# A change to a kernel

A Trainium2 kernel in Tile for eight cores. Each change is traced through the code before it is run; then its result is given, and at the end why.

## The inputs

From the reference program:

~~~python
kernel_name = 'mk_recurrent_d1_jaxref_r4_25e84b'
~~~

The reference program's inputs, by name, type and shape, before any split over the cores:

~~~text
L0_attn_hidden_states: bfloat16 [4, 512, 1024]
L0_attn_in_proj_w: bfloat16 [10304, 1024]
L0_attn_conv_weight: bfloat16 [6144, 4]
L0_attn_conv_bias: bfloat16 [6144]
L0_attn_dt_bias: bfloat16 [64]
L0_attn_A_log: bfloat16 [64]
L0_attn_D: bfloat16 [64]
L0_attn_norm_weight: bfloat16 [4096]
L0_attn_out_proj_w: bfloat16 [1024, 4096]
L0_ffn_W_res: bfloat16 [16, 1024]
L0_ffn_W_pre: bfloat16 [4, 1024]
L0_ffn_W_post: bfloat16 [4, 1024]
L0_ffn_H_res_base: bfloat16 [4, 4]
L0_ffn_H_pre_base: bfloat16 [4]
L0_ffn_H_post_base: bfloat16 [4]
L0_ffn_gate: bfloat16 [1]
L0_ffn_W_branch: bfloat16 [256, 256]
~~~

## The kernel

This version passes the check below. Parts that the changes do not touch are left out, as marked.

~~~python
import concourse.bass as bass
from concourse import mybir
from concourse.kernels.custom_comms.mesh import (
    tile_mesh_allgather_device,
    tile_mesh_alltoall_device,
)
BF = mybir.dt.bfloat16
F16 = mybir.dt.float16
F32 = mybir.dt.float32
AF = mybir.ActivationFunctionType
ALU = mybir.AluOpType
AX = mybir.AxisListType
GROUPS = [list(range(8))]
NB = 4
NC = 4
NT = NB * NC
def input_shard_spec():
    return {}
def kernel(tc, ins, outs):
    nc = tc.nc
    x_d = ins["L0_attn_hidden_states"][:, :, :].flatten_outer_dims()
    win = ins["L0_attn_in_proj_w"]
# ... lines 23 to 27 left out
    nw_d = ins["L0_attn_norm_weight"]
# ... lines 29 to 33 left out
    pid = nc.partition_id()
    ch = pid // 2
    dh = pid % 2
    ds = bass.ds
    from contextlib import ExitStack
    es = ExitStack()
    with es, nc.allow_low_precision(reason="bf16 matmul operands"), nc.allow_non_contiguous_dma(reason="small parameter loads"):
        cp = es.enter_context(tc.sbuf_pool(name="const", bufs=1))
        wk = es.enter_context(tc.sbuf_pool(name="work", bufs=2))
        ps = es.enter_context(tc.psum_pool(name="ps", bufs=1))
        early_stack = ExitStack()
        ep = early_stack.enter_context(tc.sbuf_pool(name="early", bufs=1))
        xr = ep.tile([128, NT, 1024], BF, name="xr")
        xTs = [cp.tile([128, 8, 512], BF, name=f"xT{b}") for b in range(NB)]
        wzT = cp.tile([128, 8, 512], BF, name="wzT")
        wxT = cp.tile([128, 8, 768], BF, name="wxT")
        w32T = cp.tile([128, 8, 32], BF, name="w32T")
        r2 = cp.tile([128, 4], F32, name="r2")
        mhalf = cp.tile([128, 4], F32, name="mhalf")
        nc.vector.memset(mhalf[:], -0.5)
        def bcast(ap_1d, n):
            return ap_1d.unsqueeze(0).to_broadcast([128, n])
        def load_w(dst, row0, n):
            for j in range(n):
                nc.sync.dma_start_transpose(out=dst[:, :, j * 128:(j + 1) * 128], in_=win[ds(row0 + j * 128, 128), :])
        rsa = cp.tile([128, NT], F32, name="rsa")
        mva = cp.tile([128, NT, 2], F32, name="mva")
        ves = {}
        def ln_stats(tt):
            src = xr[:, tt, :]
            st = wk.tile([128, 2, 6], F32, name="st", bufs=4)
            for i in range(2):
                nc.vector.bn_stats(out=st[:, i, :], in_=src[:, i * 512:(i + 1) * 512])
            mv, rs = mva[:, tt, :], rsa[:, tt:tt + 1]
            nc.vector.bn_aggr(out=mv, in_=st[:].rearrange("p a b -> p (a b)"))
            ve = wk.tile([128, 1], F32, name="ve", bufs=4)
            nc.vector.tensor_scalar(ve[:], mv[:, 1:2], 1e-5, None, ALU.add)
            nc.gpsimd.tensor_tensor(rs, ve[:], mhalf[:, 0:1], ALU.pow)
        ln_q = []
        def ln_pipe(tt):
            prev = ln_q.pop() if ln_q else None
            if tt is not None:
                st = wk.tile([128, 2, 6], F32, name="st", bufs=4)
# ... lines 77 to 83 left out
            if prev is not None:
                ve = wk.tile([128, 1], F32, name="ve", bufs=4)
                nc.vector.tensor_scalar(ve[:], mva[:, pt, 1:2], 1e-5, None, ALU.add)
                nc.gpsimd.tensor_tensor(rsa[:, pt:pt + 1], ve[:], mhalf[:, 0:1], ALU.pow)
        def ln_apply(tt):
            src, mv, rs = xr[:, tt, :], mva[:, tt, :], rsa[:, tt:tt + 1]
            nb = wk.tile([128, 1], F32, name="nb", bufs=4)
            nc.vector.scalar_tensor_tensor(nb[:], mv[:, 0:1], -1.0, rs, ALU.mult, ALU.mult)
            nc.scalar.activation(src, src, AF.Identity, bias=nb[:], scale=rs)
        def ln_trans(tt):
            tp = ps.tile([128, 8, 128], BF, name=("aux", "yd")[tt % 2], bufs=1)
            for k in range(8):
                nc.tensor.transpose(tp[:, k, :], xr[:, tt, k * 128:(k + 1) * 128], ident[:])
            for eng, k0 in ((nc.vector.tensor_copy, 0), (nc.scalar.copy, 4)):
                eng(xTs[0][:, k0:k0 + 4, tt * 128:(tt + 1) * 128], tp[:, k0:k0 + 4, :])
        def ln_out(tt):
            nc.sync.dma_start_transpose(out=xTs[tt // 4][:, :, tt % 4 * 128:(tt % 4 + 1) * 128], in_=xr[:, tt, :])
        hxs, hbs, szs = {}, {}, {}
        def silu2(dst, p, scale):
            th = wk.tile([128, 512], F32, name="th", bufs=2)
            nc.scalar.activation(th[:], p, AF.Tanh, scale=scale)
            nc.vector.scalar_tensor_tensor(dst, th[:], 1.0, p, ALU.add, ALU.mult)
        def proj_z(b, split=False):
            sz = wk.tile([128, 4, 512], BF, name="sz", bufs=3)
            szs[b] = sz
            for c in range(4):
                p = ps.tile([128, 512], F32, name="mm", bufs=3)
                for k in range(8):
                    nc.tensor.matmul(p[:], lhsT=xTs[b][:, k, c * 128:c * 128 + 128], rhs=wzT[:, k, :], start=(k == 0), stop=(k == 7))
                if split:
                    yield
                silu2(sz[:, c, :], p[:], 0.5)
                yield
        def proj_x(b):
            hb = wk.tile([128, 2, 515], BF, name="hb", bufs=2)
            hx = wk.tile([128, 4, 515], BF, name="hx", bufs=2)
            hbs[b] = hb
            nc.gpsimd.memset(hb[:, :, 0:3], 0.0)
            nc.gpsimd.memset(hx[:, :, 0:3], 0.0)
            for a in (4, 5, 0, 1, 2, 3):
                p = ps.tile([128, 512], F32, name="mm", bufs=3)
                for k in range(8):
                    nc.tensor.matmul(p[:], lhsT=wxT[:, k, a * 128:(a + 1) * 128], rhs=xTs[b][:, k, :], start=(k == 0), stop=(k == 7))
                nc.scalar.copy(hb[:, a - 4, 3:515] if a > 3 else hx[:, a, 3:515], p[:])
                if a == 3:
                    hxs[b] = hx
                yield
        h4s = {}
        def h4_part(m):
            h4 = wk.tile([128, 4, 4, 256], BF, name="h4", bufs=2)
            h4s[m] = h4
            hx = hxs[m // 2]
            for q in range(4):
                for k in range(4):
                    t0 = m % 2 * 256 + k
                    nc.sync.dma_start(out=h4[k * 32:(k + 1) * 32, :, q, :], in_=hx[q * 32:(q + 1) * 32, :, t0:t0 + 256])
        w32 = ep.tile([32, 1024], BF, name="w32")
        identf = cp.tile([128, 128], F32, name="identf")
        ident = cp.tile([128, 128], BF, name="ident")
        base_b = cp.tile([128, 24], BF, name="base_b")
        cwt = cp.tile([128, 2, 4], BF, name="cwt")
        w4 = cp.tile([128, 16], BF, name="w4")
        cb_bc = cp.tile([128, 2], BF, name="cb_bc")
        cb_row = cp.tile([1, 512], BF, name="cb_row")
        dtb_b = cp.tile([128, 8], BF, name="dtb_b")
        alog_b = cp.tile([128, 8], BF, name="alog_b")
        dD_b = cp.tile([128, 8], BF, name="dD_b")
        gate_b = cp.tile([128, 1], BF, name="gate_b")
        nw_c = cp.tile([128, 4], BF, name="nw_c")
        wb = cp.tile([128, 2, 256], BF, name="wb")
        onesf = cp.tile([128, 128], F32, name="onesf")
        upperf = cp.tile([128, 128], F32, name="upperf")
        ones1 = cp.tile([1, 128], BF, name="ones1")
        cwh = cp.tile([128, 8], BF, name="cwh")
        i32 = cp.tile([128, 32], BF, name="i32")
        w4h = cp.tile([128, 16], BF, name="w4h")
        wdiag = cp.tile([128, 16, 32], BF, name="wdiag")
        cdiag = cp.tile([128, 2, 4, 128], BF, name="cdiag")
        cbh = cp.tile([1, 512], BF, name="cbh")
        cbf = cp.tile([128, 2], F32, name="cbf")
        ddiag = cp.tile([128, 8, 128], BF, name="ddiag")
        nwf = cp.tile([128, 4], F32, name="nwf")
        dmask = cp.tile([128, 8], F32, name="dmask")
        cmask = cp.tile([128, 2], F32, name="cmask")
        gsel = cp.tile([128, 8], F32, name="gsel")
        glo = cp.tile([128, 2], F32, name="glo")
        dm16 = cp.tile([64, 8, 128], F16, name="dm16")
        lE = cp.tile([128, NT, 128], F16, name="lE")
        em = cp.tile([128, 128], F16, name="em")
        rEs = [cp.tile([128, 8, 128], F16, name=f"rE{i}") for i in range(2)]
        identb = lambda n: ident[:].unsqueeze(1).to_broadcast([128, n, 128])
        xnos = {}
        def cdiag_part(eng, lo, hi):
            eng.tensor_tensor(cdiag[:].rearrange("p a k c -> p (a k) c")[:, lo:hi, :], identb(hi - lo), cwh[:, lo:hi].unsqueeze(2).to_broadcast([128, hi - lo, 128]), ALU.mult)
        def small_loads():
            nc.gpsimd.dma_start(out=cwt[:, 0, :], in_=cw[ds(4096 + pid * 128, 128), :])
            yield
            nc.gpsimd.dma_start(out=cwt[:, 1, :], in_=cw[ds(5120 + pid * 128, 128), :])
            yield
            nc.gpsimd.dma_start(out=cb_bc[:, 0:1], in_=cb[ds(4096 + pid * 128, 128)].unsqueeze(1))
            yield
            nc.gpsimd.dma_start(out=cb_bc[:, 1:2], in_=cb[ds(5120 + pid * 128, 128)].unsqueeze(1))
# ... lines 186 to 191 left out
            yield
            nc.gpsimd.dma_start(out=base_b[:, 0:8], in_=bcast(hres[ds(dh * 2, 2), :].flatten(), 8))
            yield
            nc.gpsimd.dma_start(out=base_b[:, 8:16], in_=bcast(hres[ds(2 - dh * 2, 2), :].flatten(), 8))
            yield
            nc.gpsimd.dma_start(out=base_b[:, 16:20], in_=bcast(hpre[:], 4))
            yield
            nc.gpsimd.dma_start(out=base_b[:, 20:22], in_=bcast(hpost[ds(dh * 2, 2)], 2))
            yield
            nc.gpsimd.dma_start(out=base_b[:, 22:24], in_=bcast(hpost[ds(2 - dh * 2, 2)], 2))
            yield
            nc.gpsimd.dma_start(out=dD_b[:], in_=bcast(dD[ds(pid * 8, 8)], 8))
            yield
            nc.gpsimd.dma_start(out=gate_b[:], in_=bcast(gate_d[:], 1))
            yield
            nc.gpsimd.dma_start(out=nw_c[:], in_=nw_d[ds(pid * 512, 512)].rearrange("(a p) -> p a", p=128))
            yield
            nc.gpsimd.dma_start(out=wb[:], in_=wb_d[:, :].rearrange("(a p) c -> p a c", p=128))
            yield
        def pool_consts():
            nc.gpsimd.tensor_tensor(wdiag[:], i32[:].unsqueeze(1).to_broadcast([128, 16, 32]), w4h[:].unsqueeze(2).to_broadcast([128, 16, 32]), ALU.mult)
            yield
            for h in range(0, 8, 4):
                nc.gpsimd.tensor_tensor(ddiag[:, h:h + 4, :], identb(4), dD_b[:, h:h + 4].unsqueeze(2).to_broadcast([128, 4, 128]), ALU.mult)
                yield
            for h in range(0, 8, 4):
                nc.gpsimd.tensor_copy(dm16[:, h:h + 4, :], dmask[0:64, h:h + 4].unsqueeze(2).to_broadcast([64, 4, 128]))
                yield
            for q in range(1, NT, 3):
                nc.gpsimd.tensor_copy(lE[64:128, q:q + 3, :], lE[64:128, 0, :].unsqueeze(1).to_broadcast([64, 3, 128]))
                yield
            for rE in rEs:
                for h in range(0, 8, 4):
                    nc.gpsimd.tensor_copy(rE[64:128, h:h + 4, :], em[64:128, :].unsqueeze(1).to_broadcast([64, 4, 128]))
                    yield
        order = es.enter_context(ExitStack())
        order.enter_context(tc.manual_schedule(engines={mybir.EngineType.PE, mybir.EngineType.SP}))
        with tc.manual_schedule():
            for tt in range(4):
                nc.scalar.dma_start(out=xr[:, tt, :], in_=x_d[tt * 128:(tt + 1) * 128, :])
            load_w(wzT[:], pid * 512, 4)
            for tt in range(4, 8):
# ... lines 234 to 263 left out
            def one(g):
                return next(g, "end") != "end"
# ... lines 266 to 295 left out
            for tt in range(8, NT + 2):
# ... lines 297 to 301 left out
                if tt == 10:
                    nc.vector.tensor_scalar(cwh[:], cwt[:].rearrange("p a k -> p (a k)"), 0.5, None, ALU.mult)
                    cdiag_part(nc.vector, 0, 8)
                    nc.vector.tensor_reduce(i32[:], identf[:].rearrange("p (k c) -> p c k", k=4), AX.X, ALU.add)
                    nc.vector.tensor_scalar(w4h[:], w4[:], 0.5, None, ALU.mult)
                    nc.vector.tensor_scalar(cbh[:], cb_row[:], 0.5, None, ALU.mult)
                    nc.vector.tensor_scalar(cbf[:], cb_bc[:], 0.5, None, ALU.mult)
                if tt > 10:
                    one(consts)
                one(xg)
            nc.vector.tensor_scalar(nwf[:], nw_c[:], 0.5, None, ALU.mult)
            while one(xg):
                pass
        while one(consts):
            pass
        ecum = cp.tile([128, NT, 8], F32, name="ecum")
        dec = cp.tile([128, NT, 8], F32, name="dec")
        wvb = cp.tile([128, NT, 8], BF, name="wvb")
        V = cp.tile([64, 8, 128], F16, name="V")
        lgts = []
        def decays():
            dtp = ps.tile([128, NT, 32], F32, name="aux", bufs=1)
            for tt in range(NT):
                for k in range(8):
                    nc.tensor.matmul(dtp[:, tt, :], lhsT=xTs[tt // 4][:, k, tt % 4 * 128:(tt % 4 + 1) * 128], rhs=w32T[:, k, :], start=(k == 0), stop=(k == 7))
                if tt in (3, 7, 9, 11, 13, 15):
                    yield
            lgt = cp.tile([128, NT, 24], F32, name="lgt")
            nc.vector.tensor_copy(lgt[:], dtp[:, :, 0:24])
            lgts.append(lgt)
            yield
            negA = cp.tile([128, 8], F32, name="negA")
            nc.scalar.activation(negA[:], alog_b[:], AF.Exp)
            dtx = ep.tile([128, NT, 8], F32, name="dtx")
            nc.vector.tensor_tensor(dtx[:], dtp[:, :, 24:32], dtb_b[:].unsqueeze(1).to_broadcast([128, NT, 8]), ALU.add)
            dtv = ep.tile([128, NT, 8], F32, name="dtv")
            nc.scalar.activation(dtv[:], dtx[:], AF.Softplus)
            lnd = ep.tile([128, NT, 8], F32, name="lnd")
# ... lines 340 to 342 left out
            av = ep.tile([128, NT, 8], F32, name="av")
# ... lines 344 to 347 left out
            a4 = wk.tile([128, 8, 4, 16], F32, name="y", bufs=2)
            nc.vector.tensor_copy(a4[:], av[:].rearrange("p (q c) h -> p q (c h)", c=2).unsqueeze(2).to_broadcast([128, 8, 4, 16]))
            l4 = wk.tile([128, 8, 4, 16], F32, name="S", bufs=2)
            nc.gpsimd.memset(l4[:], 0.0)
            nc.vector.tensor_scalar(l4[:, :, 2:4, :], lnd[:].rearrange("p (q c) h -> p q (c h)", c=2).unsqueeze(2).to_broadcast([128, 8, 2, 16]), -1.0, None, ALU.mult)
            for half in range(2):
                yield
                c4 = ps.tile([64, 4, 128], F32, name=("aux", "yd")[half], bufs=1)
                for j in range(4):
                    q = half * 4 + j
                    nc.tensor.matmul(c4[:, j, :], lhsT=a4[:, q, :, :].rearrange("p g e -> p (g e)"), rhs=upperf[:], start=True, stop=False)
                    nc.tensor.matmul(c4[:, j, :], lhsT=l4[:, q, :, :].rearrange("p g e -> p (g e)"), rhs=identf[:], start=False, stop=True)
                hi = wk.tile([64, 4, 128], F16, name="xs", bufs=2)
                nc.vector.tensor_copy(hi[:], c4[:])
                lo = wk.tile([64, 4, 128], F16, name="xw", bufs=2)
                nc.vector.tensor_tensor(lo[:], c4[:], hi[:], ALU.subtract)
                tv = wk.tile([64, 4, 128], F16, name="yn", bufs=2)
                nc.vector.tensor_scalar(tv[:], lo[:], gsel[0:64, 1:2], glo[0:64, 1:2], ALU.mult, ALU.add)
                nc.vector.scalar_tensor_tensor(V[:, half * 4:half * 4 + 4, :], hi[:], gsel[0:64, 0:1], tv[:], ALU.mult, ALU.add)
                nc.vector.tensor_scalar(tv[:], lo[:], gsel[0:64, 3:4], glo[0:64, 0:1], ALU.mult, ALU.add)
                nc.vector.scalar_tensor_tensor(tv[:], hi[:], gsel[0:64, 2:3], tv[:], ALU.mult, ALU.add)
                for c2 in range(2):
                    nc.vector.tensor_scalar(lE[0:64, half * 8:half * 8 + 8, :].rearrange("p (q c) s -> p q c s", c=2)[:, :, c2, :], tv[:], cmask[0:64, c2:c2 + 1], None, ALU.mult)
            yield
            cum = ps.tile([128, 128], F32, name="yo", bufs=1)
            nc.tensor.matmul(cum[:], lhsT=upperf[:], rhs=avf, start=True, stop=True)
            cums = ep.tile([128, 128], F32, name="cums")
            nc.vector.tensor_copy(cums[:], cum[:])
            nc.scalar.activation(ecum[:].rearrange("p t h -> p (t h)"), cums[:], AF.Exp)
            yield
            tot = ps.tile([128, 128], F32, name="xc", bufs=1)
            nc.tensor.matmul(tot[:], lhsT=onesf[:], rhs=avf, start=True, stop=True)
            nc.scalar.activation(dec[:].rearrange("p t h -> p (t h)"), tot[:], AF.Exp)
            wv = ep.tile([128, NT, 8], F32, name="wv")
            wvf = wv[:].rearrange("p t h -> p (t h)")
            nc.vector.tensor_tensor(wvf, tot[:], cums[:], ALU.subtract)
            nc.vector.tensor_tensor(wvf, wvf, lndf, ALU.add)
            nc.scalar.activation(wvb[:].rearrange("p t h -> p (t h)"), wvf, AF.Exp)
        bcs, gms, btoks, sends, recvs = {}, {}, {}, {}, {}
        def bc_conv(b):
            hb = hbs[b]
            bcT = []
            for a in (4, 5):
                p = ps.tile([128, 512], F32, name="mm", bufs=3)
                for k in range(4):
                    nc.tensor.matmul(p[:], lhsT=cdiag[:, a - 4, k, :], rhs=hb[:, a - 4, k:k + 512], start=(k == 0), stop=(k == 3))
                th = wk.tile([128, 512], F32, name="th", bufs=2)
                nc.scalar.activation(th[:], p[:], AF.Tanh, bias=cbf[:, a - 4:a - 3])
                u = wk.tile([128, 512], F32, name="y", bufs=2)
                nc.scalar.activation(u[:], p[:], AF.Identity, bias=cbf[:, a - 4:a - 3])
                t = wk.tile([128, 512], BF, name=f"bc{a}")
                nc.vector.scalar_tensor_tensor(t[:], th[:], 1.0, u[:], ALU.add, ALU.mult)
                bcT.append(t)
            bcs[b] = bcT
        def bc_scores(b):
            BT, CT = bcs[b]
            gp = ps.tile([128, 4, 128], F32, name="yo", bufs=1)
            for c in range(4):
                nc.tensor.matmul(gp[:, c, :], lhsT=BT[:, c * 128:(c + 1) * 128], rhs=CT[:, c * 128:(c + 1) * 128], start=True, stop=True)
            gm = wk.tile([128, 4, 128], BF, name="gm")
            nc.vector.tensor_tensor(gm[:], gp[:], upperf[:].unsqueeze(1).to_broadcast([128, 4, 128]), ALU.mult)
            gms[b] = gm
        def bc_tok(b):
            BT, CT = bcs[b]
            bt = ps.tile([128, 4, 128], BF, name="yd", bufs=1)
            for c in range(3):
                nc.tensor.transpose(bt[:, c, :], BT[:, c * 128:(c + 1) * 128], ident[:])
            btok = wk.tile([128, 3, 128], BF, name="btok")
            nc.scalar.copy(btok[:], bt[:, 0:3, :])
            btoks[b] = btok
        xss, Es, yns, Ss, Sbs, xws = {}, {}, {}, {}, {}, {}
        decays1 = {}
        def build_rE(q):
            rE = rEs[q % 2]
            nc.gpsimd.tensor_tensor(rE[0:64, :, :], dm16[:], V[:, q, :].unsqueeze(1).to_broadcast([64, 8, 128]), ALU.mult)
        def p1(t):
            b, c = t // 4, t % 4
            rE = rEs[(t // 2) % 2]
            E = wk.tile([128, 8, 128], BF, name="E", bufs=2)
            Es[t] = E
            def decay(hf):
                if hf == 1 and c % 2 == 0 and t < NT - 2:
                    build_rE(t // 2 + 1)
                sp = ps.tile([128, 512], F32, name="sp", bufs=1)
                nc.tensor.matmul(sp[:], lhsT=lE[:, t, :], rhs=rE[:, hf * 4:hf * 4 + 4, :].rearrange("p h t -> p (h t)"), start=True, stop=True)
                nc.scalar.activation(E[:, hf * 4:hf * 4 + 4, :].rearrange("p h t -> p (h t)"), sp[:], AF.Exp)
            decay(0)
            decays1[t] = decay
            xc = ps.tile([128, 512], F32, name="xc", bufs=1)
            nc.tensor.matmul(xc[:], lhsT=ones1[:], rhs=cbh[:], start=True, stop=False)
            h4 = h4s[t // 2][:].rearrange("p a q t -> p (a q) t")
            for e in range(16):
                nc.tensor.matmul(xc[:, e * 32:(e + 1) * 32], lhsT=h4[:, e, t % 2 * 128:t % 2 * 128 + 128], rhs=wdiag[:, e, :], start=False, stop=(e == 15))
            xs = wk.tile([128, 512], BF, name="xs", bufs=2)
            silu2(xs[:], xc[:], 1.0)
            xss[t] = xs
            if c < 3:
                xw = wk.tile([128, 512], BF, name="xw", bufs=2)
                nc.gpsimd.tensor_tensor(xw[:].rearrange("p (h q) -> p h q", h=8), xs[:].rearrange("p (h q) -> p h q", h=8), wvb[:, t, :].unsqueeze(2).to_broadcast([128, 8, 64]), ALU.mult)
                xws[t] = xw
        def pm(t):
            E = Es[t]
            nc.vector.tensor_tensor(E[:], E[:], gms[t // 4][:, t % 4, :].unsqueeze(1).to_broadcast([128, 8, 128]), ALU.mult)
        def p2(t):
            b, c = t // 4, t % 4
            BT, CT = bcs[b]
            E, xs = Es[t], xss[t]
            y = wk.tile([128, 512], F32, name="y", bufs=2)
            if c > 0:
                yo = ps.tile([128, 512], F32, name="yo", bufs=1)
                nc.tensor.matmul(yo[:], lhsT=CT[:, c * 128:(c + 1) * 128], rhs=Sbs[t - 1][:], start=True, stop=True)
                for h in range(8):
                    nc.scalar.activation(y[:, h * 64:h * 64 + 64], yo[:, h * 64:h * 64 + 64], AF.Copy, scale=ecum[:, t, h:h + 1])
            yd = ps.tile([128, 512], F32, name="yd", bufs=1)
            for h in range(8):
                nc.tensor.matmul(yd[:, h * 64:h * 64 + 64], lhsT=E[:, h, :], rhs=xs[:, h * 64:h * 64 + 64], start=True, stop=False)
                nc.tensor.matmul(yd[:, h * 64:h * 64 + 64], lhsT=ddiag[:, h, :], rhs=xs[:, h * 64:h * 64 + 64], start=False, stop=True)
            if c == 0:
                nc.scalar.copy(y[:], yd[:])
            else:
                nc.vector.tensor_tensor(y[:], y[:], yd[:], ALU.add)
            yn = wk.tile([128, 512], BF, name="yn", bufs=2)
            ss = wk.tile([128, 1], F32, name="ss", bufs=4)
            nc.scalar.activation(yn[:], y[:], AF.Square, accum_out=ss[:])
            rs = wk.tile([128, 1], F32, name="rsg", bufs=4)
            nc.gpsimd.tensor_scalar(rs[:], ss[:], 1.0 / 512, 1e-5, ALU.mult, ALU.add)
            nc.gpsimd.tensor_tensor(rs[:], rs[:], mhalf[:, 0:1], ALU.pow)
            nc.vector.scalar_tensor_tensor(yn[:], y[:], rs[:], szs[b][:, c, :], ALU.mult, ALU.mult)
            yns[t] = yn
        def p2s(t):
            b, c = t // 4, t % 4
            if c == 3:
                return
            dS = ps.tile([128, 512], F32, name="yo", bufs=1)
            nc.tensor.matmul(dS[:], lhsT=btoks[b][:, c, :], rhs=xws[t][:], start=True, stop=True)
            Sn = wk.tile([128, 512], F32, name="S", bufs=2)
            if c == 0:
                nc.scalar.copy(Sn[:], dS[:])
            else:
                nc.gpsimd.tensor_tensor(Sn[:].rearrange("p (h q) -> p h q", h=8), Ss[t - 1][:].rearrange("p (h q) -> p h q", h=8), dec[:, t, :].unsqueeze(2).to_broadcast([128, 8, 64]), ALU.mult)
                nc.vector.tensor_tensor(Sn[:], Sn[:], dS[:], ALU.add)
            Ss[t] = Sn
            Sb = wk.tile([128, 512], BF, name="Sb", bufs=2)
            nc.scalar.copy(Sb[:], Sn[:])
            Sbs[t] = Sb
        def p3(t):
            b, c = t // 4, t % 4
            if c == 0:
                sends[b] = late.tile([128, 8, 4, 128], BF, name="send", bufs=1)
            send, yn = sends[b], yns[t]
            tp = ps.tile([128, 4, 128], BF, name="aux", bufs=1)
            for a in range(4):
                nc.tensor.transpose(tp[:, a, :], yn[:, a * 128:(a + 1) * 128], ident[:])
            for a in range(4):
                nc.scalar.activation(send[:, 2 * c, a, :], tp[:, a, :], AF.Copy, scale=nwf[:, a:a + 1])
            nc.gpsimd.tensor_copy(send[:, 2 * c + 1, :, :], send[:, 2 * c, :, :])
            if c == 3:
                recv = cp.tile([128, 8, 512], BF, name=f"xT{b}")
                tile_mesh_alltoall_device(tc, recv[:], send[:].rearrange("p s a t -> p s (a t)"), replica_groups=GROUPS)
                recvs[b] = recv
        sgs = {}
        Pg = cp.tile([128, 4, 2, 4], BF, name="Pg")
        pq = cp.tile([128, 4, 2, 4], BF, name="pq")
        idg = cp.tile([128, 128], BF, name="idg")
        def ffn_mix():
            gs = cp.tile([128, 1], F32, name="gs")
            nc.scalar.activation(gs[:], gate_b[:], AF.Tanh, scale=0.5)
            nc.vector.tensor_scalar(gs[:], gs[:], 0.5, 0.5, ALU.mult, ALU.add)
            g1 = cp.tile([128, 1], F32, name="g1")
            nc.vector.tensor_scalar(g1[:], gs[:], -1.0, 1.0, ALU.mult, ALU.add)
            nc.vector.tensor_scalar(idg[:], ident[:], g1[:], None, ALU.mult)
            L = cp.tile([128, 4, 24], F32, name="L")
            for b in range(NB):
                xn = cp.tile([128, 1024], BF, name=f"xno{b}")
                nc.gpsimd.dma_start(out=xn[:], in_=xr[:, ds(ch + 4 * b, 1), :])
                xnos[b] = xn
            r2a = cp.tile([128, NT], F32, name="r2a")
# ... lines 525 to 533 left out
            Z = cp.tile([128, 4, 4, 4], F32, name="Z")
            zs = [128, 4, 4, 4]
            nc.vector.tensor_scalar(Z[:], L[:, :, 0:16].rearrange("p b (i j) -> p b i j", i=4), 10.0, None, ALU.mult)
            m4 = cp.tile([128, 4, 4], F32, name="m4")
            s4 = cp.tile([128, 4, 4], F32, name="s4")
            P0 = cp.tile([128, 4, 4, 4], F32, name="P0")
            P = cp.tile([128, 4, 4, 4], F32, name="P")
# ... lines 541 to 548 left out
            pp = cp.tile([128, 4, 2, 4], F32, name="pp")
            pv = L[:, :, 16:24].rearrange("p b (w n) -> p b w n", w=2)
            mx = cp.tile([128, 4, 2], F32, name="mx")
# ... lines 552 to 561 left out
            sm = cp.tile([128, 4, 2], F32, name="sm")
            nc.vector.tensor_reduce(sm[:], pp[:], AX.X, ALU.add)
            nc.vector.reciprocal(sm[:], sm[:])
            nc.vector.tensor_tensor(pp[:], pp[:], sm[:].unsqueeze(3).to_broadcast([128, 4, 2, 4]), ALU.mult)
            nc.vector.tensor_tensor(pq[:], pp[:, :, 0, :].unsqueeze(2).to_broadcast([128, 4, 2, 4]), pp[:, :, 1, 0:2].unsqueeze(3).to_broadcast([128, 4, 2, 4]), ALU.mult)
            for it in range(49):
                yield
                for col in range(2):
                    view = "p b i j -> p b j i" if col else "p b i j -> p b i j"
                    nc.vector.tensor_reduce(s4[:], P[:].rearrange(view), AX.X, ALU.add)
                    nc.vector.reciprocal(s4[:], s4[:])
                    nc.vector.tensor_tensor(P[:], P[:], (cbq if col else rb)(s4), ALU.mult)
            nc.vector.tensor_scalar(Pg[:], P[:, :, 0:2, :], gs[:], None, ALU.mult)
        def ffn_out(b):
            xn = xnos[b]
            xp = ps.tile([128, 2, 2, 128], F32, name="mm", bufs=3)
            dgp = cp.tile([128, 2, 4, 128], BF, name="dg", bufs=1)
            nc.vector.tensor_tensor(dgp[:].rearrange("p i n t -> p (i n) t"), identb(8), pq[:, b, :, :].rearrange("p i n -> p (i n)").unsqueeze(2).to_broadcast([128, 8, 128]), ALU.mult)
            for i in range(2):
                for a in range(2):
                    for n in range(4):
                        nc.tensor.matmul(xp[:, i, a, :], lhsT=xn[:, n * 256 + a * 128:n * 256 + a * 128 + 128], rhs=dgp[:, i, n, :], start=(n == 0), stop=(n == 3))
            yield
            dgm = cp.tile([128, 2, 4, 128], BF, name="dg", bufs=1)
            nc.vector.tensor_tensor(dgm[:].rearrange("p i n t -> p (i n) t"), identb(8), Pg[:, b, :, :].rearrange("p i n -> p (i n)").unsqueeze(2).to_broadcast([128, 8, 128]), ALU.mult)
            xpT = cp.tile([128, 2, 2, 128], BF, name="xpT", bufs=1)
            nc.scalar.copy(xpT[:], xp[:])
            gp = ps.tile([128, 512], F32, name="mm", bufs=3)
            for i in range(2):
                o = gp[:, i * 256:(i + 1) * 256]
                for n in range(4):
                    nc.tensor.matmul(o, lhsT=dgm[:, i, n, :], rhs=xn[:, n * 256:(n + 1) * 256], start=(n == 0), stop=False)
                nc.tensor.matmul(o, lhsT=idg[:], rhs=xn[:, ds(dh * 512 + i * 256, 256)], start=False, stop=False)
                for a in range(2):
                    nc.tensor.matmul(o, lhsT=xpT[:, i, a, :], rhs=wb[:, a, :], start=False, stop=(a == 1))
            sg = cp.tile([128, 512], BF, name="sg", bufs=2)
            silu2(sg[:], gp[:], 0.5)
            sgs[b] = sg
            yield
        def load_wo():
            woT = late.tile([128, 32, 512], BF, name="woT")
            for j in range(4):
                nc.sync.dma_start_transpose(out=woT[:, :, j * 128:(j + 1) * 128], in_=wo_d[ds(dh * 512 + j * 128, 128), :])
            return woT
        def out_proj(b, keep=None):
            p = ps.tile([128, 512], F32, name="mm", bufs=3)
            recv = recvs[b]
            for kk in range(32):
                g, a = kk // 4, kk % 4
                nc.tensor.matmul(p[:], lhsT=recv[:, g, a * 128:(a + 1) * 128], rhs=woT[:, kk, :], start=(kk == 0), stop=(kk == 31))
                if kk % 8 == 7 and kk < 31:
                    yield
            if keep is None:
                final(b, p[:], cp.tile([128, 8, 512], BF, name=f"xT{b % 3}"), 0, 512)
            else:
                nc.scalar.copy(keep, p[:])
            yield
        def out_proj_last():
            recv = recvs[3]
            for hf in range(2):
                p = ps.tile([128, 256], F32, name="mm", bufs=3)
                for kk in range(32):
                    g, a = kk // 4, kk % 4
                    nc.tensor.matmul(p[:], lhsT=recv[:, g, a * 128:(a + 1) * 128], rhs=woT[:, kk, hf * 256:hf * 256 + 256], start=(kk == 0), stop=(kk == 31))
                final(3, p[:], cp.tile([128, 8, 256], BF, name=f"xT{hf}"), hf * 256, 256)
        def final(b, o, gat, c0, n):
            t = wk.tile([128, n], F32, name="th", bufs=2)
            nc.vector.scalar_tensor_tensor(t[:], o, 0.5, sgs[b][:, c0:c0 + n], ALU.mult, ALU.mult)
            res = late.tile([128, n], BF, name="res", bufs=2)
            nc.vector.tensor_tensor(res[:], t[:], xos[0][:, b, c0:c0 + n], ALU.add)
            tile_mesh_allgather_device(tc, gat[:], res[:], "R p f -> S p R f", replica_groups=GROUPS)
            o_v = out[b * 512:(b + 1) * 512, :].rearrange("(c p) (h f) -> p c h f", p=128, h=2)
            g_v = gat[:].rearrange("p (c h) f -> p c h f", h=2)
            if n == 512:
                nc.sync.dma_start(out=o_v, in_=g_v)
            else:
                for h, eng in ((0, nc.sync), (1, nc.scalar)):
                    eng.dma_start(out=o_v[:, :, h, c0:c0 + n], in_=g_v[:, :, h, :])
        xos = []
        def late_work():
            o01 = wk.tile([128, 2, 512], F32, name="hx", bufs=2)
            o2 = wk.tile([128, 512], F32, name="hx", bufs=2)
            ob = [o01[:, 0, :], o01[:, 1, :], o2[:]]
            xo = wk.tile([128, 4, 512], BF, name="sz", bufs=3)
            for b in range(NB):
                nc.gpsimd.dma_start(out=xo[:, b, :], in_=x_d[ds(ch * 128 + b * 512, 128), ds(dh * 512, 512)])
            xos.append(xo)
            gat = lambda b: cp.tile([128, 8, 512], BF, name=f"xT{b}")
            yield from out_proj(0, ob[0])
            yield from out_proj(1, ob[1])
            yield from ffn_out(0)
            final(0, ob[0], gat(0), 0, 512)
            yield from ffn_out(1)
            final(1, ob[1], gat(1), 0, 512)
            yield from out_proj(2, ob[2])
            yield from ffn_out(2)
            while 3 not in recvs:
                yield
            final(2, ob[2], gat(2), 0, 512)
            yield from ffn_out(3)
        from itertools import chain
        def step(g, n=1):
            for _ in range(n):
                if next(g, "end") == "end":
                    return
        def drain(g):
            for _ in g:
                pass
        fill = chain(proj_x(1), proj_z(1), proj_x(2), proj_z(2), proj_x(3), proj_z(3), late_work())
        dg_ = decays()
        step(dg_)
        mix = ffn_mix()
        step(mix)
        step(fill)
        for _ in dg_:
            step(fill)
            if lgts:
                break
        with tc.manual_schedule(engines={mybir.EngineType.Activation}):
            step(mix)
            step(dg_)
        drain(mix)
        step(fill)
        for _ in dg_:
            step(fill)
        h4_part(0)
        h4_part(1)
        early_stack.close()
        late = es.enter_context(tc.sbuf_pool(name="late", bufs=1, reuse_waits="tile"))
        woT = load_wo()
        step(fill)
        build_rE(0)
        bc_conv(0)
        p1(0)
        step(fill)
        decays1[0](1)
        bc_scores(0)
        bc_tok(0)
        pm(0)
        def h4_next(done):
            m = len(h4s)
            if m < 2 * NB and m // 2 in hxs and 2 * m - 3 <= done:
                h4_part(m)
        counts = [2, 2, 1, 2] + [2, 2, 1, 2] + [2, 2, 2, 2] + [2, 2, 2, 2]
        for t in range(NT):
            b, c = t // 4, t % 4
            n = counts[t]
            if t < NT - 1:
                p1(t + 1)
                h4_next(t + 1)
            step(fill)
            n -= 1
            if t < NT - 1:
                decays1[t + 1](1)
            p2(t)
            if n > 0:
                step(fill)
                n -= 1
            p2s(t)
            if c == 3 and b < 3:
                bc_scores(b + 1)
            if t < NT - 1:
                pm(t + 1)
            if t > 0:
                p3(t - 1)
            step(fill, n)
            if c == 2 and b < 3:
                bc_conv(b + 1)
            if c == 3 and b < 3:
                bc_tok(b + 1)
        step(fill)
        p3(NT - 1)
        drain(fill)
        out_proj_last()
~~~

## The check

Each version is built for the chip and then run in the instruction-level simulator with its race detector on. The run must end, and the outputs must be finite and agree with the reference within bounds. A version can fail by a data race, a semaphore race, a deadlock, NaN or inf, wrong values, a read of memory that it has not written, or a refusal by the build. The simulator fills memory that was never written with NaN and refuses most reads of bytes that still belong to an earlier tile. Tile gives a tile its slot at its first write; tiles of one tag take their slots in the order in which the code first writes them, while other ready work may be reordered; a deadlock over slots is found when the kernel is built.

## Change 1, to the kernel above

~~~diff
--- before.py
+++ after.py
@@ -104,7 +104,7 @@
             nc.scalar.activation(th[:], p, AF.Tanh, scale=scale)
             nc.vector.scalar_tensor_tensor(dst, th[:], 1.0, p, ALU.add, ALU.mult)
         def proj_z(b, split=False):
-            sz = wk.tile([128, 4, 512], BF, name="sz", bufs=3)
+            sz = wk.tile([128, 4, 512], BF, name="sz", bufs=2)
             szs[b] = sz
             for c in range(4):
                 p = ps.tile([128, 512], F32, name="mm", bufs=3)
@@ -149,7 +149,7 @@
         alog_b = cp.tile([128, 8], BF, name="alog_b")
         dD_b = cp.tile([128, 8], BF, name="dD_b")
         gate_b = cp.tile([128, 1], BF, name="gate_b")
-        nw_c = cp.tile([128, 4], BF, name="nw_c")
+        nw_r = ep.tile([32, 128], BF, name="nw_r")
         wb = cp.tile([128, 2, 256], BF, name="wb")
         onesf = cp.tile([128, 128], F32, name="onesf")
         upperf = cp.tile([128, 128], F32, name="upperf")
@@ -162,7 +162,7 @@
         cbh = cp.tile([1, 512], BF, name="cbh")
         cbf = cp.tile([128, 2], F32, name="cbf")
         ddiag = cp.tile([128, 8, 128], BF, name="ddiag")
-        nwf = cp.tile([128, 4], F32, name="nwf")
+        nwf = cp.tile([128, 32], F32, name="nwf")
         dmask = cp.tile([128, 8], F32, name="dmask")
         cmask = cp.tile([128, 2], F32, name="cmask")
         gsel = cp.tile([128, 8], F32, name="gsel")
@@ -204,7 +204,7 @@
             yield
             nc.gpsimd.dma_start(out=gate_b[:], in_=bcast(gate_d[:], 1))
             yield
-            nc.gpsimd.dma_start(out=nw_c[:], in_=nw_d[ds(pid * 512, 512)].rearrange("(a p) -> p a", p=128))
+            nc.gpsimd.dma_start(out=nw_r[:], in_=nw_d[:].rearrange("(k p) -> k p", p=128))
             yield
             nc.gpsimd.dma_start(out=wb[:], in_=wb_d[:, :].rearrange("(a p) c -> p a c", p=128))
             yield
@@ -309,7 +309,6 @@
                 if tt > 10:
                     one(consts)
                 one(xg)
-            nc.vector.tensor_scalar(nwf[:], nw_c[:], 0.5, None, ALU.mult)
             while one(xg):
                 pass
         while one(consts):
@@ -361,7 +360,7 @@
                 nc.vector.tensor_copy(hi[:], c4[:])
                 lo = wk.tile([64, 4, 128], F16, name="xw", bufs=2)
                 nc.vector.tensor_tensor(lo[:], c4[:], hi[:], ALU.subtract)
-                tv = wk.tile([64, 4, 128], F16, name="yn", bufs=2)
+                tv = wk.tile([64, 4, 128], F16, name="yn", bufs=3)
                 nc.vector.tensor_scalar(tv[:], lo[:], gsel[0:64, 1:2], glo[0:64, 1:2], ALU.mult, ALU.add)
                 nc.vector.scalar_tensor_tensor(V[:, half * 4:half * 4 + 4, :], hi[:], gsel[0:64, 0:1], tv[:], ALU.mult, ALU.add)
                 nc.vector.tensor_scalar(tv[:], lo[:], gsel[0:64, 3:4], glo[0:64, 0:1], ALU.mult, ALU.add)
@@ -380,6 +379,9 @@
             nc.scalar.activation(dec[:].rearrange("p t h -> p (t h)"), tot[:], AF.Exp)
             wv = ep.tile([128, NT, 8], F32, name="wv")
             wvf = wv[:].rearrange("p t h -> p (t h)")
+            nwp = ps.tile([128, 32], BF, name="yd", bufs=1)
+            nc.tensor.transpose(nwp[:], nw_r[:], ident[0:32, 0:32])
+            nc.vector.tensor_scalar(nwf[:], nwp[:], 0.5, None, ALU.mult)
             nc.vector.tensor_tensor(wvf, tot[:], cums[:], ALU.subtract)
             nc.vector.tensor_tensor(wvf, wvf, lndf, ALU.add)
             nc.scalar.activation(wvb[:].rearrange("p t h -> p (t h)"), wvf, AF.Exp)
@@ -404,7 +406,7 @@
             gp = ps.tile([128, 4, 128], F32, name="yo", bufs=1)
             for c in range(4):
                 nc.tensor.matmul(gp[:, c, :], lhsT=BT[:, c * 128:(c + 1) * 128], rhs=CT[:, c * 128:(c + 1) * 128], start=True, stop=True)
-            gm = wk.tile([128, 4, 128], BF, name="gm")
+            gm = wk.tile([128, 4, 128], BF, name="gm", bufs=1)
             nc.vector.tensor_tensor(gm[:], gp[:], upperf[:].unsqueeze(1).to_broadcast([128, 4, 128]), ALU.mult)
             gms[b] = gm
         def bc_tok(b):
@@ -419,7 +421,7 @@
         decays1 = {}
         def build_rE(q):
             rE = rEs[q % 2]
-            nc.gpsimd.tensor_tensor(rE[0:64, :, :], dm16[:], V[:, q, :].unsqueeze(1).to_broadcast([64, 8, 128]), ALU.mult)
+            nc.vector.tensor_tensor(rE[0:64, :, :], dm16[:], V[:, q, :].unsqueeze(1).to_broadcast([64, 8, 128]), ALU.mult)
         def p1(t):
             b, c = t // 4, t % 4
             rE = rEs[(t // 2) % 2]
@@ -466,7 +468,7 @@
                 nc.scalar.copy(y[:], yd[:])
             else:
                 nc.vector.tensor_tensor(y[:], y[:], yd[:], ALU.add)
-            yn = wk.tile([128, 512], BF, name="yn", bufs=2)
+            yn = wk.tile([128, 512], BF, name="yn", bufs=3)
             ss = wk.tile([128, 1], F32, name="ss", bufs=4)
             nc.scalar.activation(yn[:], y[:], AF.Square, accum_out=ss[:])
             rs = wk.tile([128, 1], F32, name="rsg", bufs=4)
@@ -498,8 +500,7 @@
             tp = ps.tile([128, 4, 128], BF, name="aux", bufs=1)
             for a in range(4):
                 nc.tensor.transpose(tp[:, a, :], yn[:, a * 128:(a + 1) * 128], ident[:])
-            for a in range(4):
-                nc.scalar.activation(send[:, 2 * c, a, :], tp[:, a, :], AF.Copy, scale=nwf[:, a:a + 1])
+            nc.scalar.copy(send[:, 2 * c, :, :], tp[:])
             nc.gpsimd.tensor_copy(send[:, 2 * c + 1, :, :], send[:, 2 * c, :, :])
             if c == 3:
                 recv = cp.tile([128, 8, 512], BF, name=f"xT{b}")
@@ -572,18 +573,25 @@
                     nc.vector.reciprocal(s4[:], s4[:])
                     nc.vector.tensor_tensor(P[:], P[:], (cbq if col else rb)(s4), ALU.mult)
             nc.vector.tensor_scalar(Pg[:], P[:, :, 0:2, :], gs[:], None, ALU.mult)
+        dgs, xos = {}, {}
+        def ffn_prep(b):
+            dgs[b] = []
+            xo = late.tile([128, 512], BF, name="xo", bufs=2)
+            nc.gpsimd.dma_start(out=xo[:], in_=x_d[ds(ch * 128 + b * 512, 128), ds(dh * 512, 512)])
+            xos[b] = xo
+            for nm, w in (("dgp", pq), ("dg", Pg)):
+                dg = cp.tile([128, 2, 4, 128], BF, name=nm, bufs=1)
+                nc.vector.tensor_tensor(dg[:].rearrange("p i n t -> p (i n) t"), identb(8), w[:, b, :, :].rearrange("p i n -> p (i n)").unsqueeze(2).to_broadcast([128, 8, 128]), ALU.mult)
+                dgs[b].append(dg)
         def ffn_out(b):
             xn = xnos[b]
             xp = ps.tile([128, 2, 2, 128], F32, name="mm", bufs=3)
-            dgp = cp.tile([128, 2, 4, 128], BF, name="dg", bufs=1)
-            nc.vector.tensor_tensor(dgp[:].rearrange("p i n t -> p (i n) t"), identb(8), pq[:, b, :, :].rearrange("p i n -> p (i n)").unsqueeze(2).to_broadcast([128, 8, 128]), ALU.mult)
+            dgp, dgm = dgs[b]
             for i in range(2):
                 for a in range(2):
                     for n in range(4):
                         nc.tensor.matmul(xp[:, i, a, :], lhsT=xn[:, n * 256 + a * 128:n * 256 + a * 128 + 128], rhs=dgp[:, i, n, :], start=(n == 0), stop=(n == 3))
             yield
-            dgm = cp.tile([128, 2, 4, 128], BF, name="dg", bufs=1)
-            nc.vector.tensor_tensor(dgm[:].rearrange("p i n t -> p (i n) t"), identb(8), Pg[:, b, :, :].rearrange("p i n -> p (i n)").unsqueeze(2).to_broadcast([128, 8, 128]), ALU.mult)
             xpT = cp.tile([128, 2, 2, 128], BF, name="xpT", bufs=1)
             nc.scalar.copy(xpT[:], xp[:])
             gp = ps.tile([128, 512], F32, name="mm", bufs=3)
@@ -603,6 +611,9 @@
             for j in range(4):
                 nc.sync.dma_start_transpose(out=woT[:, :, j * 128:(j + 1) * 128], in_=wo_d[ds(dh * 512 + j * 128, 128), :])
             return woT
+        def scale_wo(lo, hi):
+            for kk in range(lo, hi):
+                nc.gpsimd.tensor_scalar(woT[:, kk, :], woT[:, kk, :], nwf[:, kk:kk + 1], None, ALU.mult)
         def out_proj(b, keep=None):
             p = ps.tile([128, 512], F32, name="mm", bufs=3)
             recv = recvs[b]
@@ -628,7 +639,7 @@
             t = wk.tile([128, n], F32, name="th", bufs=2)
             nc.vector.scalar_tensor_tensor(t[:], o, 0.5, sgs[b][:, c0:c0 + n], ALU.mult, ALU.mult)
             res = late.tile([128, n], BF, name="res", bufs=2)
-            nc.vector.tensor_tensor(res[:], t[:], xos[0][:, b, c0:c0 + n], ALU.add)
+            nc.vector.tensor_tensor(res[:], t[:], xos[b][:, c0:c0 + n], ALU.add)
             tile_mesh_allgather_device(tc, gat[:], res[:], "R p f -> S p R f", replica_groups=GROUPS)
             o_v = out[b * 512:(b + 1) * 512, :].rearrange("(c p) (h f) -> p c h f", p=128, h=2)
             g_v = gat[:].rearrange("p (c h) f -> p c h f", h=2)
@@ -637,24 +648,25 @@
             else:
                 for h, eng in ((0, nc.sync), (1, nc.scalar)):
                     eng.dma_start(out=o_v[:, :, h, c0:c0 + n], in_=g_v[:, :, h, :])
-        xos = []
         def late_work():
             o01 = wk.tile([128, 2, 512], F32, name="hx", bufs=2)
             o2 = wk.tile([128, 512], F32, name="hx", bufs=2)
             ob = [o01[:, 0, :], o01[:, 1, :], o2[:]]
-            xo = wk.tile([128, 4, 512], BF, name="sz", bufs=3)
-            for b in range(NB):
-                nc.gpsimd.dma_start(out=xo[:, b, :], in_=x_d[ds(ch * 128 + b * 512, 128), ds(dh * 512, 512)])
-            xos.append(xo)
             gat = lambda b: cp.tile([128, 8, 512], BF, name=f"xT{b}")
             yield from out_proj(0, ob[0])
+            drain(mix)
+            ffn_prep(0)
             yield from out_proj(1, ob[1])
             yield from ffn_out(0)
+            ffn_prep(1)
             final(0, ob[0], gat(0), 0, 512)
+            yield
             yield from ffn_out(1)
+            ffn_prep(2)
             final(1, ob[1], gat(1), 0, 512)
             yield from out_proj(2, ob[2])
             yield from ffn_out(2)
+            ffn_prep(3)
             while 3 not in recvs:
                 yield
             final(2, ob[2], gat(2), 0, 512)
@@ -680,7 +692,7 @@
         with tc.manual_schedule(engines={mybir.EngineType.Activation}):
             step(mix)
             step(dg_)
-        drain(mix)
+        step(mix)
         step(fill)
         for _ in dg_:
             step(fill)
@@ -706,6 +718,7 @@
         for t in range(NT):
             b, c = t // 4, t % 4
             n = counts[t]
+            step(mix, 2)
             if t < NT - 1:
                 p1(t + 1)
                 h4_next(t + 1)
@@ -714,6 +727,7 @@
             if t < NT - 1:
                 decays1[t + 1](1)
             p2(t)
+            step(mix, 2)
             if n > 0:
                 step(fill)
                 n -= 1
@@ -722,8 +736,12 @@
                 bc_scores(b + 1)
             if t < NT - 1:
                 pm(t + 1)
-            if t > 0:
+            if t > 0 and (t % 4 != 1 or t == 1):
+                if t % 4 == 2 and t > 2:
+                    p3(t - 2)
                 p3(t - 1)
+            if 1 <= t <= 8:
+                scale_wo(4 * t - 4, 4 * t)
             step(fill, n)
             if c == 2 and b < 3:
                 bc_conv(b + 1)
~~~

### Trace

1. Hunks in order.
   - `sz`: 3 slots to 2.
   - `nw_c` [128,4] becomes `nw_r` [32,128] in `ep`; `nwf` grows to [128,32] F32; the load takes all of `nw_d`; the early `nwf` scaling is removed.
   - `tv` and `yn` (tag `yn`): 2 slots to 3.
   - `decays`: a transpose of `nw_r` into PSUM tag `yd`, then `nwf` from it.
   - `gm`: 1 slot. `build_rE` moves from GpSimd to VectorE.
   - `p3`: one plain copy instead of four scaled ones.
   - `ffn_prep`: new tags `xo` (late, 2) and `dgp`, beside the old tag `dg`; `ffn_out` takes `dgp` and `dg` from `dgs`.
   - `scale_wo`: scales `woT[:, kk, :]` in place on GpSimd.
   - `final` reads `xos[b]`; `late_work` loses the `xo` tile of tag `sz`, gains `drain(mix)`, the preps and a `yield`.
   - `drain(mix)` becomes `step(mix)`, with four steps per trip in the loop; `p3` calls are regrouped; `scale_wo` runs at t = 1 to 8.

2. Counting `fill` steps, as several hunks depend on them. `proj_x` yields 6 times, `proj_z` 4 times. Steps 1-6 are proj_x(1), 7-10 proj_z(1), 11-16 proj_x(2), 17-20 proj_z(2), 21-26 proj_x(3), 27-30 proj_z(3), and 31 enters `late_work`.
   Before the loop: one after `step(mix)`. `decays` yields six times for tt in (3,7,9,11,13,15) and once after `lgts.append`; one was consumed, so the first `for _ in dg_` gives 6. One more follows `step(mix)`. `step(dg_)` stops at the yield of half 0, leaving half 1, the `cum` yield and the `tot` yield: 3. One after `load_wo`, one after `p1(0)`. Total 1+6+1+3+1+1 = 13. Part of `decays` is left out; a hidden yield could only raise this count.
   Loop: t=0 takes 14, 15; t=1 takes 16, 17; t=2 takes 18; t=3 takes 19, 20; t=4 21, 22; t=5 23, 24; t=6 25; t=7 26, 27; t=8 28, 29; t=9 30, 31.

3. Is `woT` scaled before it is read? `scale_wo(4 * t - 4, 4 * t)` covers 0-3 at t=1 and 28-31 at t=8. `out_proj(0)` starts at step 31, t=9. Row block kk = 4g + a is feature kk*128 + p, and `nwf[:, kk]` holds half of nw[kk*128 + p], so the scaling moved from the sender is equivalent. GpSimd touches SBUF only here.

4. Is `nwf` produced correctly? `nw_r` [32,128] with `ident[0:32, 0:32]` gives [128,32] BF, as `nwp` is declared, and VectorE reads it from PSUM into F32. It runs in `decays`, before `early_stack.close()`, so `nw_r` is still live.

5. Does `yn` with deferred `p3` fit? t=4 runs p3(3), t=5 none, t=6 runs p3(4) and p3(5), after p2(6) has written yn(6). Tiles 4, 5, 6 are live together: three slots. The same holds at t=10 and t=14. recvs[0] exists from t=4, ahead of step 31. `send` for b=1 is first written at t=6, after the exchange of b=0 was traced.

6. `gm` with one slot: gm(1) is written by `bc_scores(1)` at t=3; the last reader of gm(0) is pm(3), traced at t=2. That is consistent.

7. Does `sz` still fit in two slots now that `xo` has left the tag? Its tiles are sz(0) to sz(3). sz(3) starts at step 27, t=7, after p2(7), the last reader of sz(1): good. sz(2) starts at step 17, in trip t=1. Both slots then hold sz(0) and sz(1). The last reader of sz(0) is `szs[b][:, c, :]` in p2(3), which is at t=3, after step 19. So the first write of sz(2) has to wait for work traced two trips later. Can VectorE simply be reordered past it?

8. VectorE and ScalarE may be reordered here, but the enclosing `manual_schedule(engines={PE, SP})` keeps PE in code order. So the question becomes whether PE reaches p2(3)'s matmuls without the sz(2) write.
   Step 17: proj_z(2), c=0 fills `mm` tile A; `silu2` writes `th` tile A by Tanh, and the `scalar_tensor_tensor` that reads both and writes `sz` waits. A of `mm` and A of `th` stay held.
   t=2: p1(3) takes the second `th` slot and frees it on writing xs(3). Step 18: c=1 fills `mm` B and takes that `th` slot; its `scalar_tensor_tensor` also writes sz(2), so it waits. Now both `th` slots (`bufs=2`) and two of three `mm` slots are held.
   End of t=2, c=2: `bc_conv(1)`. Its a=4 matmuls take the third `mm` slot. Its Tanh needs a new `th` tile, behind the two held; tiles of one tag are first written in code order, so it gets none. That Tanh is a reader of the third `mm` tile, which therefore is not released.
   The a=5 matmuls need a fourth `mm` tile: none is free. PE stops there.

9. Is p2(3) behind that point on PE? Yes: its `yd` matmuls come in trip t=3, after `bc_conv(1)` of trip t=2. The write `scalar_tensor_tensor(yn[:], y[:], rs[:], szs[b]...)` of t=3 needs `y`, which adds `yd`. So sz(0) is released only after PE passes the blocked matmul; the blocked matmul needs an `mm` slot; that needs sz(2) to get a slot; that needs sz(0). The cycle is closed. With three slots sz(2) had its own. Hidden yields would bring sz(2) no later, so they do not help.

10. Remaining places. `dgp` and `dg` with one slot: prep(1) follows ffn_out(0)'s last matmul in trace order. `xo` has two slots: xo(2) comes after prep(1), and `final(0)` is traced before it. `drain(mix)` precedes `ffn_prep(0)`, so `Pg` is complete. Much of `ffn_mix` is left out; which hidden lines read early tiles is not judged. `build_rE` on VectorE has both inputs at partition 0 in SBUF.

11. Weighing: the scaling, the transpose, the regrouped `p3` and the preps all hold in the printed lines. The one fault is `sz` with `bufs=2`: a slot cycle through `mm`, `th` and PE's fixed order, on every schedule that respects code order within tags. A slot deadlock is found when the kernel is built, ahead of any value check. The forecast is a deadlock.

Verdict before the run: it deadlocks (chance of passing: 7 in 100).

### Result

The version deadlocked.

~~~text
concourse.bass_interp.DeadlockException: Deadlock detected!
Tile dgp_3115 (needed by I-3116, InstTensorTensor from kernel.py::584) is waiting for a slot of tag 'dgp' (without tag= or offset=, a tile's tag is its name) of pool 'const' (bufs=1); all of that tag's slots are held by dgp_2798.
Tile xo_3235 (needed by I-3236, InstDMACopy from kernel.py::580) is waiting for a slot of tag 'xo' (without tag= or offset=, a tile's tag is its name) of pool 'late' (bufs=2); all of that tag's slots are held by xo_2796, xo_3113.
Tile hb_1731 (needed by I-1733, InstMemset from kernel.py::121) is waiting for a slot of tag 'hb' (without tag= or offset=, a tile's tag is its name) of pool 'work' (bufs=2); all of that tag's slots are held by hb_650, hb_958.
Tile sz_1341 (needed by I-1353, InstTensorScalarPtr from kernel.py::105) is waiting for a slot of tag 'sz' (without tag= or offset=, a tile's tag is its name) of pool 'work' (bufs=2); all of that tag's slots are held by sz_277, sz_812.
Tile mm_1522 (needed by I-1523, InstMatmult from kernel.py::395) is waiting for a slot of tag 'mm' (without tag= or offset=, a tile's tag is its name) of pool 'ps' (bufs=3); all of that tag's slots are held by mm_1342, mm_1429, mm_1511.
Tile th_1516 (needed by I-1517, InstActivation from kernel.py::397) is waiting for a slot of tag 'th' (without tag= or offset=, a tile's tag is its name) of pool 'work' (bufs=2); all of that tag's slots are held by th_1351, th_1438.
Tile h4_1714 (needed by I-1715, InstDMACopy from kernel.py::139) is waiting for a slot of tag 'h4' (without tag= or offset=, a tile's tag is its name) of pool 'work' (bufs=2); all of that tag's slots are held by h4_1154, h4_1412.
Tile dg_3117 (needed by I-3118, InstTensorTensor from kernel.py::584) is waiting for a slot of tag 'dg' (without tag= or offset=, a tile's tag is its name) of pool 'const' (bufs=1); all of that tag's slots are held by dg_2800.
[cut]
~~~

## Trying a fix

Steps 7 to 9 found this: sz_1341 is sz(2), held off by sz_277 and sz_812; mm_1522 and th_1516 are bc_conv(1)'s blocked tiles. The message is cut. With two `sz` slots, proj_z(2) must be issued after p2(3), so the fill steps move.

~~~diff
--- before.py
+++ after.py
@@ -702,5 +702,4 @@
         late = es.enter_context(tc.sbuf_pool(name="late", bufs=1, reuse_waits="tile"))
         woT = load_wo()
-        step(fill)
         build_rE(0)
         bc_conv(0)
@@ -715,5 +714,5 @@
             if m < 2 * NB and m // 2 in hxs and 2 * m - 3 <= done:
                 h4_part(m)
-        counts = [2, 2, 1, 2] + [2, 2, 1, 2] + [2, 2, 2, 2] + [2, 2, 2, 2]
+        counts = [1, 1, 1, 4] + [3, 2, 1, 2] + [2, 2, 2, 2] + [2, 2, 2, 2]
         for t in range(NT):
             b, c = t // 4, t % 4
~~~

Twelve steps now precede the loop, 13 to 15 fall in trips 0 to 2, and 16 precedes p2(3). Step 17, the first of proj_z(2), follows it. Trip 4 again ends at 22, so step 27 still follows p2(7) and later work is unmoved. hx(2) is complete before h4_part(4). No space is added. The left-out parts of ffn_mix and a fault behind the deadlock remain the main risks. Chance of passing: 80 in 100.

The patched version passed the check.

The run confirms that moving proj_z(2) behind p2(3) cures the slot cycle in the check; it was not run on a chip. The one-slot `gm` and the other parts of the change passed with it, none tested alone. "must be issued after p2(3)" is too strong: one chunk just before p2(3) would hold one `mm` and one `th` slot, with no `bc_conv` between. The patch issues one `fill` step fewer before the loop and in each of trips 0 and 1, and makes up the three in trips 3 and 4.

## Why change 1 failed

The rule comes from the statement of the check: a slot is given at first write, in code order within a tag. A write that waits for its slot also keeps every tile it reads. Before the change, `bufs=3` gave batch 2 its own slot, so its writes did not depend on p2(3), and the `mm` and `th` tiles that they read could be released before PE reached it.

On a chip. The build stops while the instructions are being ordered, so no program exists and nothing reaches a chip.

The trace in hindsight. The trace's forecast of a deadlock was right, and steps 7 to 9 decided it. The count of 13 earlier `fill` steps in step 2 recounts correctly, though it rests on `decays`, partly left out; the order of the printed ids agrees with it. Step 9 leans on PE order; the `y` tag, where `u` of the second group must be written before the `y` of p2(3), is a second closure it does not mention. The patched version keeps `scale_wo`, the `nw_r` transpose, the regrouped `p3` and one-slot `gm` as the change wrote them, and passes with them.

To carry over. When a change cuts `bufs` of a tag, find where the new tile is first written and where the oldest tile is last read; where a generator fills the tile, count its steps. If the write comes first in the code, follow which other slots the blocked write holds. It is a deadlock if the last read in turn needs one of them, or waits for the blocked write itself, by data or by an engine's fixed order, and no other slot of the tags concerned can come free.
